# A change to a kernel

A Trainium2 kernel in raw Bass. Each change is traced through the code before it is run; then its result is given, and at the end why.

## The inputs

The reference program's inputs, by name, type and shape:

~~~text
L0_attn_x: float32 [2, 1024, 512]
L0_attn_Wx: float32 [512, 512]
L0_attn_Ww: float32 [512, 512]
L0_attn_bw: float32 [512]
L0_attn_Wk: float32 [512, 512]
L0_attn_Wv: float32 [512, 512]
L0_attn_Wr: float32 [512, 512]
L0_attn_Wout: float32 [512, 512]
L0_attn_gamma: float32 [512]
L0_attn_beta: float32 [512]
L0_ffn_W1: float32 [2048, 512]
L0_ffn_W2: float32 [512, 2048]
L0_ffn_W3: float32 [2048, 512]
~~~

## The kernel

This version passes the check below. Parts that the changes do not touch are left out, as marked.

~~~python
import concourse.bass as bass
from concourse import mybir
from contextlib import ExitStack
F32 = mybir.dt.float32
F32R = mybir.dt.float32r
I32 = mybir.dt.int32
ALU = mybir.AluOpType
ACT = mybir.ActivationFunctionType
P = 128
B, T, D, H = 2, 1024, 512, 2048
NT = B * T // P
KD = D // P
TC = 512
NC = B * T // TC
TPC = TC // P
GH = 256
NG = H // GH
HT = GH // P
EPS = 1e-5
HS = 64
NPAIR = D // P
LEVELS = [1, 2, 4, 8, 16, 32, 64]
# ... lines 23 to 25 left out
        self.nc, self.dve, self.step, self.count = nc, dve, step, count
        self.v, self.y, self.t, self.half = v, y, t, half
# ... lines 28 to 40 left out
class Shared:
    def __init__(self, nc, ctx):
        def sb(name, shape, dt=F32):
            return ctx.enter_context(nc.sbuf_tensor(name, shape, dt))
        self.x0 = sb("x0", [P, TPC, D])
        self.raw = sb("raw", [P, 6, 2 * D])
# ... lines 47 to 52 stand in the diff
        self.bw = sb("bw", [P, KD])
# ... lines 54 to 56 left out
        self.var, self.rstd, self.var2, self.rstd2, self.tmp, self.half = (small[:, i, :] for i in range(6))
    def group_raw(self, b):
        return [self.raw[:, 3 * b + m, :].rearrange("p (k c) -> p k c", c=GH if m < 2 else D) for m in range(3)]
    def group0_split(self):
        return [[self.wb0[:, 2 * m + i, :].rearrange("p (k c) -> p k c", c=GH if m < 2 else D) for i in range(2)]
                for m in range(3)]
    def third(self, t, i):
        return t[:, 2 * i:2 * i + 2, :].rearrange("p a (k d) -> p (a k) d", d=D)
class Norm:
# ... lines 66 to 68 left out
        self.nc, self.sh = nc, sh
        self.root = Rsqrt(nc, dve, step, count, sh.var, sh.rstd, sh.tmp, sh.half)
        self.root2 = Rsqrt(nc, dve, step, count, sh.var2, sh.rstd2, sh.tmp, sh.half)
    def part(self, x, part):
        sh, vector, then = self.sh, self.nc.vector, self.root.then
# ... lines 74 to 89 left out
        elif part == TPC + 9:
            then(vector.tensor_tensor(sh.rstd, sh.rstd, sh.rstd2, ALU.mult))
    def normed(self, x, j):
# ... lines 93 to 98 stand in the diff
    DQ = D // 4
    QT = 4
    with ExitStack() as ctx:
        def sb(name, shape, dt=F32):
            return ctx.enter_context(nc.sbuf_tensor(name, shape, dt))
        def sem(name):
            return ctx.enter_context(nc.semaphore(name))
# ... lines 106 to 119 stand in the diff
        had_loaded = sem("had_loaded")
        wx_loaded = sem("wx_loaded")
        wo_loaded = sem("wo_loaded")
        x_loaded = sem("prep_x_loaded")
        consts_loaded = sem("consts_loaded")
        group_loaded = [sem(f"group_loaded{m}") for m in range(2)]
        had_ready = sem("had_ready")
# ... lines 127 to 132 stand in the diff
        copied_w = sem("copied_w")
        w2_stored = sem("w2_stored")
        hi_ready = sem("prep_hi_ready")
        lo_ready = sem("prep_lo_ready")
        small_stored = sem("small_stored")
# ... lines 138 to 144 stand in the diff
        def _(sp):
            w2_v = w2t.rearrange("(b p) d -> p b d", p=P)
            w2p_v = w2p.rearrange("g p h d -> p g h d")
            def load(dst, src, signal):
                sp.dma_start(dst, src).then_inc(signal, 16)
# ... lines 150 to 152 left out
            load(had_sb[:, :, :], had, had_loaded)
            load_w2(1)
            load(wx_sb[:, :, :], wxt.rearrange("(k p) d -> p k d", p=P), wx_loaded)
# ... lines 156 to 162 stand in the diff
            for dst, src in ((sh.ident, ident), (sh.gamma, gamma), (sh.beta, beta), (sh.bw, bw)):
                load(dst[:, :], src, consts_loaded)
            for q in range(4):
                sp.wait_ge(copied, 4 * (q + 1))
# ... lines 167 to 180 left out
        def _(dve):
# ... lines 182 to 185 left out
            for q in range(4):
# ... lines 187 to 190 left out
                for s in range(STAGES):
                    if s:
                        dve.wait_ge(flown, 2 * STAGES * q + 2 * s)
                    src, dst = (pair[(s + i) % 2].rearrange("p (n two h) d -> p n two (h d)", two=2, h=1 << s)
# ... lines 195 to 213 stand in the diff
                if q == 2:
                    split_lo(0)
            split_lo(1)
# ... lines 217 to 244 stand in the diff
                act.wait_ge(split_loaded[n], 16)
                nc.scalar.activation(splits[n][1], splits[n][0], ACT.Copy).then_inc(hi_ready, 1)
            def other_high(q):
                act.wait_ge(flown, 2 * STAGES * (q + 1))
                if q >= 2:
                    act.wait_ge(prod, 4 * (q - 1))
# ... lines 251 to 269 stand in the diff
        def sem(name):
            return ctx.enter_context(nc.semaphore(f"{tag}_{name}"))
# ... lines 272 to 278 stand in the diff
        raw = [sh.group_raw(b) for b in range(2)]
        w_hi, w_lo = ([[parts[i] for parts in split] for split in (sh.group0_split(), w_odd)] for i in range(2))
# ... lines 281 to 284 left out
        xn, ident = sh.xn, sh.ident
# ... lines 286 to 293 left out
        down = [bank(f"down{i}") for i in range(TPC)]
# ... lines 295 to 302 left out
        xn_ready = sem("xn_ready")
        transposed = sem("transposed")
        xt_hi_ready = sem("xt_hi_ready")
        xt_ready = sem("xt_ready")
# ... lines 307 to 310 left out
        hi_done = sem("hi_done")
# ... lines 312 to 318 stand in the diff
        xin_v = x_in.rearrange("(c n p) d -> c p n d", p=P, n=TPC)
        xout_v = x_out.rearrange("(n p) d -> p n d", p=P)
        def parts_split(g3):
            return g3 - 2
        @block.sync
        def _(sp):
            def load_part(g, b, m):
                sp.dma_start(raw[b][m], (w1g, w3g, w2p)[m][g]).then_inc(raw_loaded[m][b], 16)
            def load_x(c):
# ... lines 328 to 333 stand in the diff
            load_x(3)
# ... lines 335 to 345 left out
            for t in range(NT):
                sp.wait_ge(added, (STEPS - NC) * TPC + t + 1)
                sp.dma_start(xout_v[:, t, :], x[t // TPC][:, t % TPC, :]).then_inc(stored, 16)
# ... lines 349 to 355 stand in the diff
                for m in range(first, 3):
                    pool.wait_ge(weights_hi, parts_split(g3 + m + 1))
                    nc.gpsimd.tensor_tensor(w_lo[b][m], raw[b][m], w_hi[b][m], ALU.subtract).then_inc(weights_lo, 1)
# ... lines 359 to 363 left out
            if mix_weights:
                for n in range(4):
                    pool.wait_ge(mix_hi, n + 1)
                    nc.gpsimd.tensor_tensor(mix_split[n][1], mix_raw[n], mix_split[n][0], ALU.subtract).then_inc(mix_lo, 1)
        @block.tensor
        def _(pe):
# ... lines 370 to 377 stand in the diff
                        last = nc.tensor.transpose(down[j][:, cols], xn[:, j, cols], ident[:, :])
                    last.then_inc(transposed, 1)
            def up(n, j, h, group3):
                b, c = (j // NC) % 2, j % NC
                cols = slice(h * P, (h + 1) * P)
                for m, (psum, done, used) in enumerate(((gate[h], gate_done, silu_done), (lin[h], lin_done, hid_done))):
                    hi, lo = w_hi[b][m], w_lo[b][m]
                    if c == 0 and h == 0 and not (isinstance(n, int) and n == 0):
                        pe.wait_ge(weights_lo, parts_split(group3 + m + 1))
                    if not (isinstance(n, int) and n == 0):
                        pe.wait_ge(used, HT * n + h - 1)
                    for k in range(KD):
                        nc.tensor.matmul(psum[:, :], hi[:, k, cols], xt_hi[c][:, k, :], start=(k == 0), stop=False)
                        nc.tensor.matmul(psum[:, :], hi[:, k, cols], xt_lo[c][:, k, :], start=False, stop=False)
                        last = nc.tensor.matmul(psum[:, :], lo[:, k, cols], xt_hi[c][:, k, :],
                                                start=False, stop=(k == KD - 1))
                    last.then_inc(done, 1)
            def downs(n, j, group3, free):
# ... lines 396 to 400 left out
                for t in range(TPC):
                    free(t)
                    cols = slice(t * P, (t + 1) * P)
                    for h in range(HT):
                        nc.tensor.matmul(down[t][:, :], hid_hi[:, s, h, cols], hi[:, h, :], start=(h == 0), stop=False)
                        nc.tensor.matmul(down[t][:, :], hid_hi[:, s, h, cols], lo[:, h, :], start=False, stop=False)
                        last = nc.tensor.matmul(down[t][:, :], hid_lo[:, s, h, cols], hi[:, h, :],
                                                start=False, stop=(h == HT - 1))
                    last.then_inc(down_done, 1)
# ... lines 410 to 425 stand in the diff
            with pe.Fori(1, NG // 2) as i:
                for j in range(PER):
                    for h in range(HT):
# ... lines 429 to 432 left out
        @block.scalar
# ... lines 434 to 443 stand in the diff
                    act.wait_ge(hid_done, HT * n + h - 1)
                nc.scalar.activation(silu[:, h, :], gate[h][:, :], ACT.Silu).then_inc(silu_done, 1)
                act.wait_ge(hid_done, HT * n + h + 1)
                if not (isinstance(n, int) and n < 2):
                    act.wait_ge(down_done, TPC * n - TPC)
                nc.scalar.activation(hid_hi[:, j % 2, h, :], hid[:, h, :], ACT.Copy).then_inc(hi_done, 1)
            def hidden(n, j):
                for h in range(HT):
                    hidden_tile(n, j, h)
# ... lines 453 to 464 left out
            def turn(i):
                last = isinstance(i, int) and i == NG // 2 - 1
                for j in range(PER):
# ... lines 468 to 470 left out
                    if j == NC + 1 and not last:
# ... lines 472 to 486 stand in the diff
                    high_parts(0, 32, NC * TPC)
# ... lines 488 to 493 left out
        def _(dve):
# ... lines 495 to 498 left out
            norm = Norm(nc, dve, ln_step, count, sh)
            def normed(c):
                dve.wait_ge(x_loaded[c], 16)
# ... lines 502 to 516 stand in the diff
                if not (isinstance(n, int) and n == 0):
                    dve.wait_ge(lo_done, HT * n + h - 1)
                nc.vector.tensor_tensor(hid[:, h, :], silu[:, h, :], lin[h][:, :], ALU.mult).then_inc(hid_done, 1)
                dve.wait_ge(hi_done, HT * n + h + 1)
                nc.vector.tensor_tensor(hid_lo[:, j % 2, h, :], hid[:, h, :], hid_hi[:, j % 2, h, :],
                                        ALU.subtract).then_inc(lo_done, 1)
            def hidden(n, j):
                for h in range(HT):
                    hidden_tile(n, j, h)
            def add(n, j, before):
                c = j % NC
                for t in range(TPC):
                    dve.wait_ge(down_done, TPC * n + t + 1)
                    if before:
# ... lines 531 to 545 stand in the diff
                for j in range(PER):
                    hidden(PER * i + j, j)
# ... lines 548 to 557 left out
            if mix_weights:
# ... lines 559 to 565 stand in the diff
    L = 2 + len(LEVELS)
    UPD = 1 + len(LEVELS)
    ON_DVE = 6
    ON_ACT = L - ON_DVE
    OFF = [2 * TC - (2 * TC >> i) for i in range(len(LEVELS) + 1)]
    SPC = NPAIR
    NORM_PARTS = Norm.TWICE
    NORM_AT = {(u, l): L * u + l for u in range(2) for l in range(L) if L * u + l < NORM_PARTS}
# ... lines 574 to 581 stand in the diff
                yield (u - du) // SPC, j
    with ExitStack() as ctx:
        def sb(name, shape, dt=F32):
            return ctx.enter_context(nc.sbuf_tensor(f"mix_{name}", shape, dt))
        def sem(name):
            return ctx.enter_context(nc.semaphore(f"mix_{name}"))
        WR, WK, WXW, WV, WO = range(5)
        wo_split = sb("wo_split", [P, 2, KD, D], F32R)
        w_hi, w_lo = ([sh.xt[:, c, i] for c in range(3)] + [sh.third(sh.wb0, i), wo_split[:, i]] for i in range(2))
        x = sh.x0
        xres = sb("xres", [P, 2, D])
        xn, z = sh.xn[:, 0:2], sh.xn[:, 2:4]
        zt_rest = sb("zt_rest", [P, 3, KD, TC], F32R)
# ... lines 595 to 600 stand in the diff
        rsum = sb("rsum", [P, TC])
        mt = sb("mt", [P, 2, 2 * Q, P])
        ktok = sb("ktok", [P, TC])
        state = sb("state", [P, 2, Q - 1, P])
# ... lines 605 to 610 stand in the diff
        def bank(name):
            return ctx.enter_context(nc.psum_tensor(f"mix_{name}", [P, TC], F32))
        row = [bank(f"row{i}") for i in range(2)]
        pj = [bank(f"pj{i}") for i in range(2)]
# ... lines 615 to 620 stand in the diff
        group_loaded = [sem(f"group_loaded{m}") for m in range(2)]
# ... lines 622 to 627 stand in the diff
        cleared = sem("cleared")
        negated = sem("negated")
        ln_step = sem("ln_step")
        xn_ready = sem("xn_ready")
        transposed = sem("transposed")
        z_ready = sem("z_ready")
        zhi_ready = sem("zhi_ready")
        zt_ready = sem("zt_ready")
        v_done = sem("v_done")
        v_ready = sem("v_ready")
        proj_done = sem("proj_done")
        proj_used = sem("proj_used")
        lv_done = sem("lv_done")
        kept_dve = sem("kept_dve")
        kept_act = sem("kept_act")
# ... lines 643 to 651 left out
        yhi_ready = sem("yhi_ready")
        yt_ready = sem("yt_ready")
        out_done = sem("out_done")
        res_done = sem("res_done")
# ... lines 656 to 664 stand in the diff
                sp.dma_start(x[:, :, :], xin_v[n % B, n // B]).then_inc(x_loaded, 16)
            def load_res(n, j):
                sp.dma_start(xres[:, j % 2, :], xin_v[n % B, n // B][:, j, :]).then_inc(res_loaded[j % 2], 16)
# ... lines 668 to 673 stand in the diff
            load_x(1)
            for n in range(NC):
# ... lines 676 to 685 stand in the diff
                        sp.dma_start(group0[m][0], src[0]).then_inc(group_loaded[m], 16)
# ... lines 687 to 698 stand in the diff
                pool.wait_ge(zhi_ready, TPC * n + j + 1)
                cols = slice(j * P, (j + 1) * P)
                nc.gpsimd.tensor_tensor(zt_lo[n % 2][:, :, cols], z[:, j % 2, :].rearrange("p (k t) -> p k t", k=KD),
# ... lines 702 to 714 left out
        def _(pe):
            def half_product(psum, half, lhs_hi, lhs_lo, rhs_hi, rhs_lo, cols, done):
                for kk in range(half * KD // 2, (half + 1) * KD // 2):
                    for n, (lhs, rhs) in enumerate(((lhs_hi, rhs_hi), (lhs_hi, rhs_lo), (lhs_lo, rhs_hi))):
                        last = nc.tensor.matmul(psum, lhs[:, kk, cols], rhs[:, kk, :], start=(kk == 0 and n == 0),
                                                stop=(kk == KD - 1 and n == 2))
                if half:
                    last.then_inc(done, 1)
            def transposes(n, j):
                t = TPC * n + j
                if t >= 2:
                    pe.wait_ge(xn_ready, normed_here(t + 1))
                if j >= 2:
                    pe.wait_ge(z_ready, t - 1)
# ... lines 729 to 735 stand in the diff
                last.then_inc(transposed, 1)
            def v_proj(n, j, part):
                t = TPC * n + j
                if part == 0:
# ... lines 740 to 748 stand in the diff
                if part == 0:
# ... lines 750 to 763 stand in the diff
                if third == 0:
# ... lines 765 to 776 left out
            def level(u, l):
# ... lines 778 to 798 left out
                last.then_inc(lv_done, 1)
            def k_transposes(u):
# ... lines 801 to 806 stand in the diff
                last.then_inc(kt_done, 1)
# ... lines 808 to 816 left out
            def outputs(u):
# ... lines 818 to 823 left out
                for q in range(Q):
# ... lines 825 to 827 left out
                    for h in range(2):
                        hp = slice(h * HS, (h + 1) * HS)
                        last = nc.tensor.matmul(yb[hp, cols], v[n % 2][:, q, p * P + h * HS:p * P + (h + 1) * HS],
                                                mt[:, ub, 2 * q + h, :], start=False, stop=True, skip_group_check=True)
# ... lines 832 to 837 stand in the diff
                for l in range(L):
                    if u < NU:
# ... lines 840 to 844 left out
                    if u and l == 4:
# ... lines 846 to 864 stand in the diff
# ... lines 865 to 877 left out
                nc.scalar.activation(zt_hi[n % 2][:, :, j * P:(j + 1) * P],
                                     z[:, j % 2, :].rearrange("p (k t) -> p k t", k=KD), ACT.Copy).then_inc(zhi_ready, 1)
            def v_tile(n, j):
# ... lines 881 to 887 stand in the diff
# ... lines 888 to 926 left out
            def ktok_copy(u):
# ... lines 928 to 930 left out
# ... lines 931 to 939 stand in the diff
                nc.scalar.activation(group0[m][1], group0[m][0], ACT.Copy).then_inc(group_hi, 1)
            for j in range(TPC):
# ... lines 942 to 947 stand in the diff
                for l in range(L):
                    if u < NU and l >= ON_DVE:
# ... lines 950 to 954 left out
                    if u and l == 2:
# ... lines 956 to 963 stand in the diff
                    for n, i in tiles_at(V_AT, u, l):
                        if n + 1 < NC and i % 2:
# ... lines 966 to 971 stand in the diff
            def count():
# ... lines 973 to 982 left out
            def normed(n, j):
                t = TPC * n + j
                if t >= 2:
                    dve.wait_ge(transposed, t - 1)
                nc.vector.tensor_scalar(xn[:, j % 2, :], x[:, j, :], sh.mv[:, j, 0:1], sh.rstd[:, j:j + 1],
                                        ALU.subtract, ALU.mult).then_inc(xn_ready, 1)
# ... lines 989 to 1037 left out
            def next_state(u, q):
# ... lines 1039 to 1048 left out
                for h in range(2):
# ... lines 1050 to 1052 left out
                    nc.vector.scalar_tensor_tensor(
                        out=new, in0=old, scalar=decay[hp, ub, OFF[-1] + q:OFF[-1] + q + 1],
                        in1=ks[hp, q * P + h * HS:q * P + (h + 1) * HS],
# ... lines 1056 to 1068 stand in the diff
            nc.vector.tensor_scalar(neg_bw[:, :], sh.bw[:, :], -1.0, None, ALU.mult).then_inc(negated, 1)
            dve.wait_ge(masks_loaded, 16)
            dve.wait_ge(cleared, 5)
            for u in range(NU + 1):
                for l in range(L):
# ... lines 1074 to 1091 left out
                    if u == NU and l < TPC:
                        if l == 0:
                            dve.wait_ge(transposed, NT)
                            dve.wait_ge(zt_ready, NT)
                        norm.normed(x, l).then_inc(next_xn_ready, 1)
# ... lines 1097 to 1105 stand in the diff
    def scratch(name, shape, dt=F32):
        return nc.dram_tensor(name, shape, dt, kind="Internal").ap()
    w2p = scratch("w2p", [NG, P, HT, D])
    wxw = scratch("wxw", [P, KD, D])
    wo_hi = scratch("wo_hi", [P, KD, D])
    wo_lo = scratch("wo_lo", [P, KD, D])
    x1 = scratch("x1", [B * T, D])
    x2 = scratch("x2", [B * T, D])
    wr_v, wk_v, wv_v = (w.rearrange("(k p) d -> p k d", p=P) for w in (wr, wk, wv))
# ... lines 1115 to 1123 stand in the diff
    from concourse.bass_utils import run_bass_kernel_spmd
    arr = {n: np.asarray(a) for n, a in inputs.items()}
    up = lambda w: np.ascontiguousarray(w.reshape(NG, GH, KD, P).transpose(0, 3, 2, 1))
    cols = lambda v: np.ascontiguousarray(v.reshape(KD, P).T)
# ... lines 1128 to 1131 left out
    masks = [s == t] + [(s // (2 * m) == t // (2 * m)) & (s % (2 * m) < m) & (t % (2 * m) >= m) for m in LEVELS[:4]]
# ... lines 1133 to 1157 left out
~~~

## The check

Each version is built for the chip and then run in the instruction-level simulator with its race detector on. The run must end, and the outputs must be finite and agree with the reference within bounds. A version can fail by a data race, a semaphore race, a deadlock, NaN or inf, wrong values, a read of memory that it has not written, or a refusal by the build. The simulator fills memory that was never written with NaN and refuses most reads of bytes that still belong to an earlier tile. The race detector takes semaphore waits and drains, with what follows from them, as order. Queue order serves between TensorE's matmuls and transposes, except in the row-tile case below; on another engine it does not order a compute instruction's write after an earlier compute instruction's read, whatever the distance. It also counts as data races, when nothing orders them, two engines on one PSUM bank and 32-partition quadrant, reads included; two matmuls from different row tiles of one tiling mode into one bank and quadrant; and two Pool instructions in which different Q7 cores both read or both write the same 16 partitions, the cores being counted from each operand's start partition. A wait on an engine's compute instruction covers its earlier compute instructions. Most reads of SBUF or PSUM bytes last written under another tensor's name are refused, padding included.

## Change 1, to the kernel above

~~~diff
--- before.py
+++ after.py
@@ -47,6 +47,7 @@
         self.wb0 = sb("wb0", [P, 6, 2 * D], F32R)
         self.xt = sb("xt", [P, 3, 2, KD, TC], F32R)
         self.xn = sb("xn", [P, TPC, D])
+        self.stored = [ctx.enter_context(nc.semaphore(f"stored{i}")) for i in range(2)]
         self.ident = sb("ident", [P, P])
         self.gamma = sb("gamma", [P, KD])
         self.beta = sb("beta", [P, KD])
@@ -93,6 +94,14 @@
         sh = self.sh
         return self.nc.vector.tensor_scalar(sh.xn[:, j, :], x[:, j, :], sh.mv[:, j, 0:1], sh.rstd[:, j:j + 1],
                                             ALU.subtract, ALU.mult)
+def transposed_high(nc, act, xt, psum, j, transposed, count):
+    act.wait_ge(transposed, count)
+    return nc.scalar.activation(xt[:, 0, :, j * P:(j + 1) * P], psum[:, :].rearrange("p (k t) -> p k t", k=KD), ACT.Copy)
+def transposed_low(nc, dve, xt, psum, j, hi_ready, count):
+    dve.wait_ge(hi_ready, count)
+    cols = slice(j * P, (j + 1) * P)
+    return nc.vector.tensor_tensor(xt[:, 1, :, cols], psum[:, :].rearrange("p (k t) -> p k t", k=KD),
+                                   xt[:, 0, :, cols], ALU.subtract)
 def prepare_weights(nc, sh, x, w1g, w3g, w2t, wxt, ww, wo, had, ident, gamma, beta, bw, w2p, wxw, wo_hi, wo_lo):
     NB = H // P
     STAGES = 3
@@ -106,14 +115,15 @@
         fly = sb("fly", [P, 4, NB, DQ])
         other = sb("other", [P, 2, NB, DQ])
         other_hi, other_lo = (sh.xt[:, i].rearrange("p q k t -> p q (k t)").rearrange("p q (b d) -> p q b d", d=DQ)
-                              for i in range(2))
+                              for i in (1, 2))
         had_sb = sb("had_sb", [P, 2, P])
         had_r = sb("had_r", [P, 2, P], F32R)
         wx_sb = sb("wx_sb", [P, KD, D])
         ww_sb = sb("ww_sb", [P, KD, D])
         wxw_sb = sb("wxw_sb", [P, KD, D])
-        wo_sb = sb("wo_sb", [P, KD, D])
-        wo_hi_sb, wo_lo_sb = sh.xt[:, 2, 0], sh.xt[:, 2, 1]
+        wo_sb = sh.third(sh.raw, 2)
+        wo_hi_sb = sh.third(sh.wb0, 2)
+        wo_lo_sb = sb("wo_lo_sb", [P, KD, D], F32R)[:, :, :]
         ps = [ctx.enter_context(nc.psum_tensor(f"prep_ps{i}", [P, D], F32)) for i in range(4)]
         ps_w = [ctx.enter_context(nc.psum_tensor(f"prep_ps_w{i}", [P, D], F32)) for i in range(2)]
         w2_loaded = [sem(f"w2_loaded{q}") for q in range(4)]
@@ -127,6 +137,10 @@
         flown = sem("flown")
         other_hi_ready = sem("other_hi_ready")
         other_lo_ready = sem("other_lo_ready")
+        last_lo_ready = sem("last_lo_ready")
+        transposed = sem("prep_transposed")
+        xt_hi_ready = sem("prep_xt_hi_ready")
+        xt_ready = sem("prep_xt_ready")
         prod = sem("prod")
         prod_w = sem("prod_w")
         copied = sem("copied")
@@ -138,7 +152,7 @@
         ln_step = sem("prep_ln_step")
         xn_ready = sem("prep_xn_ready")
         block = ctx.enter_context(nc.Block())
-        splits = [(wo_sb[:, :, :], wo_hi_sb, wo_lo_sb)]
+        splits = [(wo_sb, wo_hi_sb, wo_lo_sb)]
         splits += [(raw, hi, lo) for raw, (hi, lo) in zip(sh.group_raw(0)[:2], sh.group0_split()[:2])]
         split_loaded = [wo_loaded] + group_loaded
         @block.sync
@@ -156,7 +170,7 @@
             load(ww_sb[:, :, :], ww.rearrange("(k p) d -> p k d", p=P), wx_loaded)
             load_w2(2)
             load_w2(3)
-            load(wo_sb[:, :, :], wo.rearrange("(k p) d -> p k d", p=P), wo_loaded)
+            load(wo_sb, wo.rearrange("(k p) d -> p k d", p=P), wo_loaded)
             load(sh.x0[:, :, :], x.rearrange("(c n p) d -> c p n d", p=P, n=TPC)[0], x_loaded)
             for m, src in enumerate((w1g, w3g)):
                 load(sh.group_raw(0)[m], src[0], group_loaded[m])
@@ -195,19 +209,23 @@
                                 for i in range(2))
                     nc.vector.tensor_tensor(dst[:, :, 0], src[:, :, 0], src[:, :, 1], ALU.add).then_inc(flown, 1)
                     nc.vector.tensor_tensor(dst[:, :, 1], src[:, :, 0], src[:, :, 1], ALU.subtract).then_inc(flown, 1)
+            dve.wait_ge(other_hi_ready, 4)
+            nc.vector.tensor_tensor(other_lo[:, 1], other[:, 1], other_hi[:, 1], ALU.subtract).then_inc(last_lo_ready, 1)
             norm = Norm(nc, dve, ln_step, count, sh)
             dve.wait_ge(x_loaded, 16)
             for part in range(Norm.ONCE):
                 norm.part(sh.x0, part)
             for j in range(TPC):
                 norm.normed(sh.x0, j).then_inc(xn_ready, 1)
+            for j in range(TPC):
+                transposed_low(nc, dve, sh.xt[:, 0], ps_w[j % 2], j, xt_hi_ready, j + 1).then_inc(xt_ready, 1)
         @block.gpsimd
         def _(pool):
             def split_lo(n):
                 raw, hi, lo = splits[n]
                 pool.wait_ge(hi_ready, n + 1)
                 nc.gpsimd.tensor_tensor(lo, raw, hi, ALU.subtract).then_inc(lo_ready, 1)
-            for q in range(4):
+            for q in range(3):
                 pool.wait_ge(other_hi_ready, q + 1)
                 nc.gpsimd.tensor_tensor(other_lo[:, q % 2], other[:, q % 2], other_hi[:, q % 2],
                                         ALU.subtract).then_inc(other_lo_ready, 1)
@@ -217,28 +235,52 @@
             split_lo(2)
         @block.tensor
         def _(pe):
-            pe.wait_ge(had_ready, 1)
-            for q in range(4):
-                pe.wait_ge(other_lo_ready, q + 1)
+            def transform(q):
                 for part in range(4):
                     if q:
                         pe.wait_ge(copied, 4 * (q - 1) + part + 1)
                     low = QT * (part % 2)
-                    for half in range(2):
-                        tiles = slice(low + half * NB // 2, low + half * NB // 2 + QT)
-                        sign = 1 if part >= 2 and half else 0
-                        for n, term in enumerate((other_hi, other_lo)):
+                    halves = [(slice(low + half * NB // 2, low + half * NB // 2 + QT), 1 if part >= 2 and half else 0)
+                              for half in range(2)]
+                    for n, term in enumerate((other_hi, other_lo)):
+                        if n and part == 0:
+                            if q < 3:
+                                pe.wait_ge(other_lo_ready, q + 1)
+                            else:
+                                pe.wait_ge(last_lo_ready, 1)
+                        for tiles, sign in halves:
                             last = nc.tensor.matmul(ps[part][:, :], had_r[:, sign, :], term[:, q % 2, tiles, :],
-                                                    start=(half == 0 and n == 0), stop=(half == 1 and n == 1))
+                                                    start=(n == 0 and tiles.start == low),
+                                                    stop=(n == 1 and tiles.start > low))
                     last.then_inc(prod, 1)
-                if q == 0:
+            def small_product(m):
+                if m == 0:
                     pe.wait_ge(wx_loaded, 32)
-                if q >= 2:
-                    pe.wait_ge(copied_w, q - 1)
+                if m >= 2:
+                    pe.wait_ge(copied_w, m - 1)
                 for k in range(KD):
-                    last = nc.tensor.matmul(ps_w[q % 2][:, :], wx_sb[:, k, q * P:(q + 1) * P], ww_sb[:, k, :],
+                    last = nc.tensor.matmul(ps_w[m % 2][:, :], wx_sb[:, k, m * P:(m + 1) * P], ww_sb[:, k, :],
                                             start=(k == 0), stop=(k == KD - 1))
                 last.then_inc(prod_w, 1)
+            pe.wait_ge(had_ready, 1)
+            for q in range(4):
+                pe.wait_ge(other_hi_ready, q + 1)
+                transform(q)
+                if q < 3:
+                    small_product(q)
+                if q == 2:
+                    small_product(3)
+            pe.wait_ge(consts_loaded, 16 * 4)
+            for j in range(TPC):
+                pe.wait_ge(xn_ready, j + 1)
+                if j < 2:
+                    pe.wait_ge(copied_w, 3 + j)
+                else:
+                    pe.wait_ge(xt_ready, j - 1)
+                for k in range(KD):
+                    cols = slice(k * P, (k + 1) * P)
+                    last = nc.tensor.transpose(ps_w[j % 2][:, cols], sh.xn[:, j, cols], sh.ident[:, :])
+                last.then_inc(transposed, 1)
         @block.scalar
         def _(act):
             def split_hi(n):
@@ -251,19 +293,27 @@
                 nc.scalar.activation(other_hi[:, q % 2], other[:, q % 2], ACT.Copy).then_inc(other_hi_ready, 1)
             act.wait_ge(had_loaded, 16)
             nc.scalar.activation(had_r[:, :, :], had_sb[:, :, :], ACT.Copy).then_inc(had_ready, 1)
+            def small_copy(m):
+                act.wait_ge(prod_w, m + 1)
+                nc.scalar.activation(wxw_sb[:, m, :], ps_w[m % 2][:, :], ACT.Copy).then_inc(copied_w, 1)
             other_high(0)
             for q in range(4):
+                if q + 1 < 4:
+                    other_high(q + 1)
+                if q == 3:
+                    small_copy(2)
+                    small_copy(3)
                 for part in range(4):
                     act.wait_ge(prod, 4 * q + part + 1)
                     nc.scalar.activation(fly[:, q, QT * part:QT * part + QT, :], ps[part][:, :], ACT.Copy,
                                          scale=0.5 / H ** 0.5).then_inc(copied, 1)
-                if q + 1 < 4:
-                    other_high(q + 1)
-                act.wait_ge(prod_w, q + 1)
-                nc.scalar.activation(wxw_sb[:, q, :], ps_w[q % 2][:, :], ACT.Copy).then_inc(copied_w, 1)
+                if q < 2:
+                    small_copy(q)
                 if q:
                     split_hi(q - 1)
-def feed_forward(nc, sh, tag, x_in, x_out, w1g, w3g, w2p, mix_weights):
+            for j in range(TPC):
+                transposed_high(nc, act, sh.xt[:, 0], ps_w[j % 2], j, transposed, j + 1).then_inc(xt_hi_ready, 1)
+def feed_forward(nc, sh, tag, x_in, x_out, w1g, w3g, w2p, in_stored, stored, mix_weights):
     with ExitStack() as ctx:
         def sb(name, shape, dt=F32):
             return ctx.enter_context(nc.sbuf_tensor(f"{tag}_{name}", shape, dt))
@@ -272,7 +322,8 @@
         x_rest = sb("x_rest", [P, NC - 1, TPC, D])
         x = [sh.x0] + [x_rest[:, c] for c in range(NC - 1)]
         xt_last = sb("xt_last", [P, 2, KD, TC], F32R)
-        xt_hi, xt_lo = ([sh.xt[:, c, i] for c in range(NC - 1)] + [xt_last[:, i]] for i in range(2))
+        xt = [sh.xt[:, c] for c in range(NC - 1)] + [xt_last]
+        xt_hi, xt_lo = ([chunk[:, i] for chunk in xt] for i in range(2))
         wb1 = sb("wb1", [P, 6, 2 * D], F32R)
         w_odd = [[wb1[:, 2 * m + i, :].rearrange("p (k c) -> p k c", c=GH if m < 2 else D) for i in range(2)]
                  for m in range(3)]
@@ -312,7 +363,7 @@
         lo_done = sem("lo_done")
         down_done = sem("down_done")
         added = sem("added")
-        stored = sem("stored")
+        stored = stored or sem("stored")
         block = ctx.enter_context(nc.Block())
         STEPS = NG * NC
         PER = 2 * NC
@@ -328,6 +379,8 @@
                 sp.dma_start(x[c], xin_v[c]).then_inc(x_loaded[c], 16)
             def load_mix(n):
                 sp.dma_start(mix_raw[n], mix_weights[n]).then_inc(mix_loaded[n], 16)
+            if in_stored:
+                sp.wait_ge(*in_stored)
             load_x(1)
             load_part(0, 0, 2)
             load_x(2)
@@ -349,7 +402,8 @@
                 if mix_weights and t == 2 * TPC - 1:
                     sp.wait_ge(mix_lo, 1)
                     load_mix(3)
-            sp.wait_ge(stored, 16 * NT)
+            if not mix_weights:
+                sp.wait_ge(stored, 16 * NT)
         @block.gpsimd
         def _(pool):
             def low_parts(g3, b, first=0):
@@ -370,8 +424,7 @@
             def transposes(c, free):
                 for j in range(TPC):
                     t = c * TPC + j
-                    if c:
-                        pe.wait_ge(xn_ready, t - TPC + 1)
+                    pe.wait_ge(xn_ready, t - TPC + 1)
                     free(j)
                     for k in range(KD):
                         cols = slice(k * P, (k + 1) * P)
@@ -410,16 +463,15 @@
             def banks_added(n):
                 return lambda t: pe.wait_ge(added, TPC * n - TPC + t + 1)
             def lo_written(c):
-                return lambda t: pe.wait_ge(xt_ready, TPC * c + t + 1)
-            transposes(0, lambda j: None)
+                return lambda t: pe.wait_ge(xt_ready, TPC * (c - 1) + t + 1)
             for n in range(PER):
                 g3 = 3 * (n // NC)
-                if n < NC:
-                    pe.wait_ge(xt_ready, TPC * (n + 1))
-                up(n, n, 0, g3)
+                if 1 <= n < NC:
+                    pe.wait_ge(xt_ready, TPC * n)
+                for h in range(HT):
+                    up(n, n, h, g3)
                 if n + 1 < NC:
-                    transposes(n + 1, lo_written(n) if n < 2 else lambda j: pe.wait_ge(added, TPC * (n - 2) + j + 1))
-                up(n, n, 1, g3)
+                    transposes(n + 1, (lambda j: None, lo_written(1), lambda j: pe.wait_ge(added, TPC * (n - 2) + j + 1))[n])
                 if n:
                     downs(n - 1, n - 1, 3 * ((n - 1) // NC), lo_written(n + 1) if n + 1 < NC else
                           lo_written(NC - 1) if n < 3 else banks_added(n - 1))
@@ -434,10 +486,7 @@
         def _(act):
             def transposed_hi(c):
                 for j in range(TPC):
-                    t = c * TPC + j
-                    act.wait_ge(transposed, t + 1)
-                    nc.scalar.activation(xt_hi[c][:, :, j * P:(j + 1) * P],
-                                         down[j][:, :].rearrange("p (k t) -> p k t", k=KD), ACT.Copy).then_inc(xt_hi_ready, 1)
+                    transposed_high(nc, act, xt[c], down[j], j, transposed, TPC * (c - 1) + j + 1).then_inc(xt_hi_ready, 1)
             def hidden_tile(n, j, h):
                 act.wait_ge(gate_done, HT * n + h + 1)
                 if not (isinstance(n, int) and n == 0):
@@ -472,15 +521,11 @@
                         high_parts(0, 16 * i + 32, (2 * i + 1) * NC * TPC)
                     if j > NC and last and mix_weights:
                         mix_high(j - NC - 1)
-            transposed_hi(0)
             high_parts(0, 16, None, 2)
             for n in range(PER):
+                hidden(n, n)
                 if n + 1 < NC:
-                    hidden_tile(n, n, 0)
                     transposed_hi(n + 1)
-                    hidden_tile(n, n, 1)
-                else:
-                    hidden(n, n)
                 if n == 1:
                     high_parts(1, 16, None)
                 if n == NC + 1:
@@ -502,15 +547,12 @@
                 for part in range(Norm.ONCE):
                     norm.part(x[c], part)
                 for j in range(TPC):
-                    dve.wait_ge(transposed, TPC * (c - 1) + j + 1)
+                    if c > 1:
+                        dve.wait_ge(transposed, TPC * (c - 2) + j + 1)
                     norm.normed(x[c], j).then_inc(xn_ready, 1)
             def transposed_lo(c):
                 for j in range(TPC):
-                    t = c * TPC + j
-                    dve.wait_ge(xt_hi_ready, t + 1)
-                    cols = slice(j * P, (j + 1) * P)
-                    nc.vector.tensor_tensor(xt_lo[c][:, :, cols], down[j][:, :].rearrange("p (k t) -> p k t", k=KD),
-                                            xt_hi[c][:, :, cols], ALU.subtract).then_inc(xt_ready, 1)
+                    transposed_low(nc, dve, xt[c], down[j], j, xt_hi_ready, TPC * (c - 1) + j + 1).then_inc(xt_ready, 1)
             def hidden_tile(n, j, h):
                 dve.wait_ge(silu_done, HT * n + h + 1)
                 dve.wait_ge(lin_done, HT * n + h + 1)
@@ -531,15 +573,13 @@
                         dve.wait_ge(added, TPC * n - NC * TPC + t + 1)
                     xt = x[c][:, t, :]
                     nc.vector.tensor_tensor(xt, xt, down[t][:, :], ALU.add).then_inc(added, 1)
-            transposed_lo(0)
+            normed(1)
             for n in range(PER):
+                hidden(n, n)
                 if n + 1 < NC:
-                    normed(n + 1)
-                    hidden_tile(n, n, 0)
                     transposed_lo(n + 1)
-                    hidden_tile(n, n, 1)
-                else:
-                    hidden(n, n)
+                if n + 2 < NC:
+                    normed(n + 2)
                 if n >= 1:
                     add(n - 1, n - 1, n - 1 >= NC)
             def turn(i):
@@ -559,7 +599,7 @@
                 for j in range(2):
                     norm.normed(x[0], j).then_inc(xn_ready, 1)
             add(STEPS - 1, PER - 1, True)
-def mixing(nc, sh, x_in, x_out, w1g, w3g, wo_hi_in, wo_lo_in, masks_in):
+def mixing(nc, sh, x_in, x_out, w1g, w3g, wo_hi_in, wo_lo_in, masks_in, in_stored, last_stored):
     NU = NC * NPAIR
     CPB = T // TC
     Q = TC // P
@@ -574,8 +614,14 @@
     T_AT = {(2, 0): 0, (2, 2): 1, (2, 3): 2, (2, 5): 3}
     XN_AT = {(2, 1): 2, (2, 3): 3}
     V_AT = {(2, 8): 0, (3, 0): 1, (3, 2): 2, (3, 5): 3, (3, 7): 4, (4, 0): 5, (4, 2): 6, (4, 5): 7}
-    V0_AT = {(0, 1 + i): i for i in range(8)}
     O_AT = {(5, i): i for i in range(8)}
+    O_LATE = {(NC * NPAIR - 1, i): i for i in range(8)}
+    def out_at(u, l):
+        for n, i in tiles_at(O_AT, u, l):
+            if n < NC - 2:
+                yield n, i
+        if (u, l) in O_LATE:
+            yield NC - 2, O_LATE[u, l]
     def tiles_at(table, u, l):
         for (du, dl), j in table.items():
             if dl == l and (u - du) % SPC == 0 and 0 <= (u - du) // SPC < NC:
@@ -595,6 +641,7 @@
         zt_hi = [sh.third(sh.wb0, 2), zt_rest[:, 0]]
         zt_lo = [zt_rest[:, 1], zt_rest[:, 2]]
         v = [sh.third(sh.raw, 0), sh.third(sh.raw, 2)]
+        group0 = [(raw, hi, lo) for raw, (hi, lo) in zip(sh.group_raw(0)[:2], sh.group0_split()[:2])]
         r = sb("r", [P, 2, 2, TC])
         k = sb("k", [P, 2, TC])
         decay = sh.raw[:, 2:4, :]
@@ -605,6 +652,7 @@
         carry = sb("carry", [P, B, NPAIR, P])
         yt_hi = sb("yt_hi", [P, NPAIR, TC], F32R)
         yt_lo = sb("yt_lo", [P, NPAIR, TC], F32R)
+        y_t = [(yt_hi, yt_lo)] * (NC - 1) + [(zt_hi[NC % 2], zt_lo[NC % 2])]
         masks = sb("masks", [P, ON_DVE - 1, P], I32)
         neg_bw = sb("neg_bw", [P, KD])
         ident, gamma, beta = sh.ident, sh.gamma, sh.beta
@@ -615,6 +663,7 @@
         lv = [bank(f"lv{i}") for i in range(2)]
         yb = bank("yb")
         ks = bank("ks")
+        last_out = row + pj
         masks_loaded = sem("masks_loaded")
         wo_loaded = sem("wo_loaded")
         next_x_loaded = sem("next_x_loaded")
@@ -622,6 +671,9 @@
         group_hi = sem("group_hi")
         group_lo = sem("group_lo")
         next_xn_ready = sem("next_xn_ready")
+        next_transposed = sem("next_transposed")
+        next_hi_ready = sem("next_hi_ready")
+        next_xt_ready = sem("next_xt_ready")
         x_loaded = sem("x_loaded")
         res_loaded = [sem(f"res_loaded{i}") for i in range(2)]
         x_stored = [sem(f"x_stored{i}") for i in range(2)]
@@ -656,9 +708,10 @@
         block = ctx.enter_context(nc.Block())
         xin_v = x_in.rearrange("(b c n p) d -> b c p n d", b=B, c=CPB, p=P)
         xout_v = x_out.rearrange("(b c n p) d -> b c n p d", b=B, c=CPB, p=P)
+        def v_bank(n, j):
+            return (row if n else (ks, yb))[j % 2]
         def normed_here(tiles):
             return tiles - 2
-        group0 = [(raw, hi, lo) for raw, (hi, lo) in zip(sh.group_raw(0)[:2], sh.group0_split()[:2])]
         @block.sync
         def _(sp):
             def load_x(n):
@@ -668,6 +721,7 @@
             sp.dma_start(masks[:, :, :], masks_in).then_inc(masks_loaded, 16)
             for i, src in enumerate((wo_hi_in, wo_lo_in)):
                 sp.dma_start(wo_split[:, i].bitcast(F32), src).then_inc(wo_loaded, 16)
+            sp.wait_ge(*in_stored)
             load_res(0, 0)
             load_res(0, 1)
             sp.wait_ge(xn_ready, normed_here(TPC))
@@ -676,10 +730,8 @@
                 if n + 2 < NC:
                     sp.wait_ge(xn_ready, normed_here(TPC * (n + 2)))
                     load_x(n + 2)
-                if n + 1 == NC:
+                if n == NC - 2:
                     sp.wait_ge(xn_ready, normed_here(NT))
-                    for i in range(2):
-                        sp.wait_ge(x_stored[i], 16 * 2)
                     sp.dma_start(x[:, :, :], xout_v[0, 0].rearrange("n p d -> p n d")).then_inc(next_x_loaded, 16)
                     sp.wait_ge(y_done, NPAIR * (NC - 1))
                     for m, src in enumerate((w1g, w3g)):
@@ -687,12 +739,12 @@
                 for j in range(TPC):
                     t = TPC * n + j
                     sp.wait_ge(res_done, t + 1)
-                    sp.dma_start(xout_v[n % B, n // B, j], xres[:, j % 2, :]).then_inc(x_stored[j % 2], 16)
-                    if t + 2 < NT:
+                    if t + 2 >= NT:
+                        sp.dma_start(xout_v[n % B, n // B, j], xres[:, j % 2, :]).then_inc(last_stored, 16)
+                    else:
+                        sp.dma_start(xout_v[n % B, n // B, j], xres[:, j % 2, :]).then_inc(x_stored[j % 2], 16)
                         sp.wait_ge(x_stored[j % 2], 16 * (t // 2 + 1))
                         load_res((t + 2) // TPC, (t + 2) % TPC)
-            for i in range(2):
-                sp.wait_ge(x_stored[i], 16 * NT // 2)
         @block.gpsimd
         def _(pool):
             def z_lo(n, j):
@@ -729,7 +781,7 @@
                 elif n >= 2:
                     pe.wait_ge(res_done, TPC * (n - 2) + j + 3)
                 elif n:
-                    pe.wait_ge(v_ready, j + 3)
+                    pe.wait_ge(z_ready, j + 3)
                 for kk in range(KD):
                     cols = slice(kk * P, (kk + 1) * P)
                     last = nc.tensor.transpose(row[j % 2][:, cols], xn[:, j % 2, cols], ident[:, :])
@@ -740,9 +792,9 @@
                     pe.wait_ge(zt_ready, t + 1)
                     if j >= 2:
                         pe.wait_ge(v_ready, t - 1)
-                    else:
+                    elif n:
                         pe.wait_ge(z_ready, TPC * n + j + 3)
-                half_product(row[j % 2][:, :], part, zt_hi[n % 2], zt_lo[n % 2], w_hi[WV], w_lo[WV],
+                half_product(v_bank(n, j)[:, :], part, zt_hi[n % 2], zt_lo[n % 2], w_hi[WV], w_lo[WV],
                              slice(j * P, (j + 1) * P), v_done)
             def out_proj(n, j, part):
                 t = TPC * n + j
@@ -750,14 +802,39 @@
                     pe.wait_ge(yt_ready, NPAIR * (n + 1))
                     if j >= 2:
                         pe.wait_ge(res_done, t - 1)
-                    elif n + 1 < NC:
+                    else:
                         pe.wait_ge(v_ready, TPC * (n + 1) + j + 3)
-                    else:
-                        pe.wait_ge(res_done, t - 2)
                     if n == 0:
                         pe.wait_ge(wo_loaded, 32)
-                half_product(row[j % 2][:, :], part, yt_hi, yt_lo, w_hi[WO], w_lo[WO],
+                half_product(row[j % 2][:, :], part, *y_t[n], w_hi[WO], w_lo[WO],
                              slice(j * P, (j + 1) * P), out_done)
+            def out_last(j, pairs):
+                if pairs.start == 0:
+                    pe.wait_ge(yt_ready, NU - 1)
+                    if j < 2:
+                        pe.wait_ge(res_done, TPC * (NC - 1) - 1 + j)
+                    else:
+                        pe.wait_ge(proj_used, 3 * NU)
+                else:
+                    pe.wait_ge(yt_ready, NU)
+                hi, lo = y_t[NC - 1]
+                cols = slice(j * P, (j + 1) * P)
+                for kk in pairs:
+                    for n, (lhs, rhs) in enumerate(((hi, w_hi[WO]), (hi, w_lo[WO]), (lo, w_hi[WO]))):
+                        last = nc.tensor.matmul(last_out[j][:, :], lhs[:, kk, cols], rhs[:, kk, :],
+                                                start=(kk == 0 and n == 0), stop=(kk == NPAIR - 1 and n == 2))
+                if pairs.stop == NPAIR:
+                    last.then_inc(out_done, 1)
+            def next_transposes(j):
+                pe.wait_ge(next_xn_ready, j + 1)
+                if j < 2:
+                    pe.wait_ge(kept_act, ON_ACT * NU)
+                else:
+                    pe.wait_ge(next_xt_ready, j - 1)
+                for kk in range(KD):
+                    cols = slice(kk * P, (kk + 1) * P)
+                    last = nc.tensor.transpose(lv[j % 2][:, cols], sh.xn[:, j, cols], ident[:, :])
+                last.then_inc(next_transposed, 1)
             def project(u, part):
                 n, p, job, third = u // NPAIR, u % NPAIR, part // 3, part % 3
                 i3 = 3 * u + job
@@ -801,6 +878,8 @@
                 pe.wait_ge(updated, UPD * (u + 1))
                 if u:
                     pe.wait_ge(carried, 2 * u)
+                else:
+                    pe.wait_ge(v_ready, TPC)
                 for q in range(Q):
                     cols = slice(q * P, (q + 1) * P)
                     last = nc.tensor.transpose(ks[:, cols], k[:, u % 2, cols], ident[:, :])
@@ -832,6 +911,8 @@
                 last.then_inc(y_done, 1)
             for j in range(TPC):
                 transposes(0, j)
+            for i in range(2 * TPC):
+                v_proj(0, i // 2, i % 2)
             for part in range(9):
                 project(0, part)
             for u in range(NU + 1):
@@ -846,19 +927,20 @@
                         k_times_v(u - 1)
                     if u and l == 7:
                         outputs(u - 1)
-                    if (u, l) in V0_AT:
-                        v_proj(0, V0_AT[u, l] // 2, V0_AT[u, l] % 2)
                     for n, j in tiles_at(T_AT, u, l):
                         if n + 1 < NC:
                             transposes(n + 1, j)
                     for n, i in tiles_at(V_AT, u, l):
                         if n + 1 < NC:
                             v_proj(n + 1, i // 2, i % 2)
-                    for n, i in tiles_at(O_AT, u, l):
-                        if n + 1 < NC:
-                            out_proj(n, i // 2, i % 2)
-            for i in range(2 * TPC):
-                out_proj(NC - 1, i // 2, i % 2)
+                    for n, i in out_at(u, l):
+                        out_proj(n, i // 2, i % 2)
+                    if u == NU and l in (2, 3, 5, 6):
+                        out_last((2, 3, 5, 6).index(l), range(NPAIR - 1))
+                    if u == NU and l in (4, 5, 6, 7):
+                        next_transposes(l - 4)
+            for j in range(TPC):
+                out_last(j, range(NPAIR - 1, NPAIR))
         @block.scalar
         def _(act):
             def z_tile(n, j):
@@ -881,7 +963,7 @@
                 act.wait_ge(v_done, TPC * n + j + 1)
                 if n >= 2:
                     act.wait_ge(y_done, NPAIR * (n - 1))
-                nc.scalar.activation(v[n % 2][:, j, :], row[j % 2][:, :], ACT.Copy).then_inc(v_ready, 1)
+                nc.scalar.activation(v[n % 2][:, j, :], v_bank(n, j)[:, :], ACT.Copy).then_inc(v_ready, 1)
             def projected(u, job):
                 i3, ub, p = 3 * u + job, u % 2, u % NPAIR
                 act.wait_ge(proj_done, i3 + 1)
@@ -931,9 +1013,13 @@
                 nc.scalar.activation(ktok[:, :], ks[:, :], ACT.Copy).then_inc(ktok_ready, 1)
             def y_hi(u):
                 act.wait_ge(y_done, u + 1)
-                if u >= NPAIR:
-                    act.wait_ge(out_done, TPC * (u // NPAIR))
-                nc.scalar.activation(yt_hi[:, u % NPAIR, :], yb[:, :], ACT.Copy).then_inc(yhi_ready, 1)
+                n = u // NPAIR
+                if n == NC - 1:
+                    act.wait_ge(proj_done, 3 * NPAIR * n)
+                    act.wait_ge(v_done, TPC * n)
+                elif n:
+                    act.wait_ge(out_done, TPC * n)
+                nc.scalar.activation(y_t[n][0][:, u % NPAIR, :], yb[:, :], ACT.Copy).then_inc(yhi_ready, 1)
             def group_high(m):
                 act.wait_ge(group_loaded[m], 16)
                 act.wait_ge(v_done, NT)
@@ -942,6 +1028,8 @@
                 z_tile(0, j)
             act.wait_ge(cleared, 2)
             act.wait_ge(negated, 1)
+            for j in range(TPC):
+                v_tile(0, j)
             for job in range(3):
                 projected(0, job)
             for u in range(NU + 1):
@@ -956,8 +1044,6 @@
                         ktok_copy(u - 1)
                     if u and l == 8:
                         y_hi(u - 1)
-                    if V0_AT.get((u, l), 0) % 2:
-                        v_tile(0, V0_AT[u, l] // 2)
                     for n, j in tiles_at(T_AT, u, l):
                         if n + 1 < NC:
                             z_tile(n + 1, j)
@@ -966,6 +1052,9 @@
                             v_tile(n + 1, i // 2)
                     if u == NU - 1 and l in (4, 7):
                         group_high(l // 6)
+                    if u == NU and 4 <= l < 8:
+                        act.wait_ge(proj_done, 3 * NU)
+                        transposed_high(nc, act, sh.xt[:, 0], lv[l % 2], l - 4, next_transposed, l - 3).then_inc(next_hi_ready, 1)
         @block.vector
         def _(dve):
             steps = [0]
@@ -1056,13 +1145,14 @@
                         op0=ALU.mult, op1=ALU.add).then_inc(state_step if q < Q - 1 else carried, 1)
             def y_lo(u):
                 dve.wait_ge(yhi_ready, u + 1)
-                nc.vector.tensor_tensor(yt_lo[:, u % NPAIR, :], yb[:, :], yt_hi[:, u % NPAIR, :],
-                                        ALU.subtract).then_inc(yt_ready, 1)
+                hi, lo = (part[:, u % NPAIR, :] for part in y_t[u // NPAIR])
+                nc.vector.tensor_tensor(lo, yb[:, :], hi, ALU.subtract).then_inc(yt_ready, 1)
             def residual(n, j):
                 t = TPC * n + j
                 dve.wait_ge(out_done, t + 1)
                 dve.wait_ge(res_loaded[j % 2], 16 * (t // 2 + 1))
-                nc.vector.tensor_tensor(xres[:, j % 2, :], xres[:, j % 2, :], row[j % 2][:, :],
+                bank = last_out[j] if n == NC - 1 else row[j % 2]
+                nc.vector.tensor_tensor(xres[:, j % 2, :], xres[:, j % 2, :], bank[:, :],
                                         ALU.add).then_inc(res_done, 1)
             for j in range(2, TPC):
                 normed(0, j)
@@ -1097,9 +1187,11 @@
                     for n, j in tiles_at(XN_AT, u, l):
                         if n + 1 < NC:
                             normed(n + 1, j)
-                    for n, i in tiles_at(O_AT, u, l):
-                        if n + 1 < NC and i % 2:
+                    for n, i in out_at(u, l):
+                        if i % 2:
                             residual(n, i // 2)
+                    if u == NU and 4 <= l < 8:
+                        transposed_low(nc, dve, sh.xt[:, 0], lv[l % 2], l - 4, next_hi_ready, l - 3).then_inc(next_xt_ready, 1)
             for j in range(TPC):
                 residual(NC - 1, j)
 def build(nc, x, w1g, w3g, w2t, wxt, ww, wk, wv, wr, wo, bw, gamma, beta, had, ident, masks, out):
@@ -1115,9 +1207,9 @@
     with ExitStack() as ctx:
         sh = Shared(nc, ctx)
         prepare_weights(nc, sh, x, w1g, w3g, w2t, wxt, ww, wo, had, ident, gamma, beta, bw, w2p, wxw, wo_hi, wo_lo)
-        feed_forward(nc, sh, "ffn1", x, x1, w1g, w3g, w2p, (wr_v, wk_v, wxw, wv_v))
-        mixing(nc, sh, x1, x2, w1g, w3g, wo_hi, wo_lo, masks)
-        feed_forward(nc, sh, "ffn2", x2, out, w1g, w3g, w2p, None)
+        feed_forward(nc, sh, "ffn1", x, x1, w1g, w3g, w2p, None, sh.stored[0], (wr_v, wk_v, wxw, wv_v))
+        mixing(nc, sh, x1, x2, w1g, w3g, wo_hi, wo_lo, masks, (sh.stored[0], 16 * NT), sh.stored[1])
+        feed_forward(nc, sh, "ffn2", x2, out, w1g, w3g, w2p, (sh.stored[1], 16 * 2), None, None)
 def kernel(**inputs):
     import numpy as np
     import concourse.bacc as bacc
~~~

### Trace

1. The diff, hunk by hunk.
- `Shared`: two semaphores `stored0`, `stored1`; helpers `transposed_high` and `transposed_low`.
- `prepare_weights`: `other_hi/lo` move to `sh.xt[:, 1]` and `[:, 2]`; `wo_sb` to `raw[4:6]`, `wo_hi_sb` to `wb0[4:6]`, `wo_lo_sb` new; four semaphores; the q=3 low part moves to DVE; chunk 0 is transposed here through `ps_w`; PE and ACT loops are reordered.
- `feed_forward`: `in_stored`, `stored` arguments; chunk 0 transposes go; the final `stored` wait stays only without `mix_weights`; counts drop by TPC.
- `mixing`: chunk 0 `v_proj` first, on `ks`/`yb`; chunk 2 output at u=15; chunk 3 output uses `zt_hi[0]`/`zt_lo[0]` and banks `row + pj`; next transposes on `lv`; the last stores signal `last_stored`; end waits go.
- `build`: passes `stored0` with 16*16 and `stored1` with 32.

2. Preparation, low parts. DVE writes `other_lo[:, 1]` for q=3 after `dve.wait_ge(other_hi_ready, 4)`. Could PE still be reading q=1's low part? ACT's `other_high(3)` first meets `act.wait_ge(prod, 4 * (q - 1))`, which is prod >= 8, the end of `transform(1)`. The Pool write of q=1 precedes that through PE. This closes.

3. Preparation, progress.
- ACT issues high(0), high(1), copies of q=0, small_copy(0), high(2), copies of q=1, small_copy(1), high(3), copies of q=2, then small_copy(2), small_copy(3), copies of q=3.
- PE issues transform(0), small(0), transform(1), small(1), transform(2), small(2), small(3), transform(3).
- small(3) needs `copied_w` 2, given at q=1. ACT's small_copy(3) needs `prod_w` 4, given before transform(3). There is no cycle.
- Transposes j=0,1 need `copied_w` 3 and 4, freeing both `ps_w` banks; j=2,3 need `xt_ready` 1 and 2.

4. Preparation, memory. `wo_sb` is `raw[4:6]`, while `group_raw(0)[:2]` is `raw[0:2]`. `wo_hi_sb` is `wb0[4:6]`, while the group-0 splits use `wb0[0:4]`. `xt[:, 0]` is no longer scratch here. Removing `wo_sb` and adding `wo_lo_sb` leaves the space equal (8 KiB each per partition).

5. Feed-forward counts. Chunk c now has transposes numbered from 4(c-1).
- n=0: `up` on chunk 0, then transposes(1) on `xn_ready` 1..4 from `normed(1)`.
- n=1: `xt_ready` 4, then transposes(2) guarded by `lo_written(1)`, counts 1..4, then downs(0) under `lo_written(2)`, 5..8.
- n=2: transposes(3) wait `added` 1..4; DVE makes `add(0)` at its n=1, after `normed(3)`, which needs `transposed` 5..8 from PE's n=1.
- n=3: `xt_ready` 12 comes from `transposed_lo(3)`. This is consistent and free of a cycle.

6. Mixing, chunk 3 outputs. `y_hi(12..15)` write `zt_hi[0]`, read by projections of chunk 2 and `v_proj(2)`. The waits are `proj_done` 36 and `v_done` 12, covering u=0..11 and chunks 0..2. DVE's write of `zt_lo[0]` follows `yhi_ready`. Closed.

7. Mixing, banks. `out_last(0)` and `(1)` wait `res_done` 11 and 12, the reads of `row0` (t=10) and `row1` (t=11). `out_last(2)` and `(3)` wait `proj_used` 48. `next_transposes` on `lv` wait `kept_act` 48, and `transposed_high` into `xt[:, 0]`, the old WR weights, waits `proj_done` 48. `k_transposes(0)` waits `v_ready` 4 before using `ks`.

8. Mixing, SP order at n=2. `xn_ready` 14 arrives near u=10; `y_done` 12 at u=12; chunk 2 outputs start at u=15, so SP is not needed earlier. The x1 reads need no part here; `xout_v[0, 0]` was stored at t=0..3, and those stores were each met by `x_stored` waits. `raw[0:2]`, which is `v[0]`, is last read at u=11. Closed.

9. End of mixing. Stores t=14,15 read `xres` with no wait at the end. Does ffn2 write those bytes early? `xres` follows the 16 KiB `wo_split`, so it occupies bytes 16..20 KiB of the block's space. ffn2 allocates `x_rest` first, 3*4*512*4 = 24 KiB, over the same bytes if both stacks start after `Shared`. `x_rest` is filled by `load_x(c)`, issued after `sp.wait_ge(*in_stored)` with 32, the full total of two DMAs. Closed.

10. End of ffn1, the counterpart. The store loop is `sp.dma_start(xout_v[:, t, :], x[t // TPC][:, t % TPC, :]).then_inc(stored, 16)`, and the closing `sp.wait_ge(stored, 16 * NT)` now runs only `if not mix_weights`. ffn1 has `mix_weights`, so stores t=4..15 may still be reading `ffn1_x_rest` when its stack is released.

11. What does mixing write there first? Its SP issues `sp.dma_start(wo_split[:, i].bitcast(F32), src).then_inc(wo_loaded, 16)` for i=0,1, and only then `sp.wait_ge(*in_stored)`. `wo_split` is mixing's first allocation, 2*4*512*4 = 16 KiB, and `x_rest` is ffn1's first, 24 KiB. With the stacks based alike, `wo_split` covers `x_rest` chunks 1 and 2, the sources of stores t=4..11.

12. Is there another order? Could issue on SP's queue serve? The Trainium skill's DMA page says nothing orders DMAs across the 16 engines, and that the completion semaphore is the ordering an author has. The check does not accept queue order for a compute instruction's write after an earlier compute instruction's read on an engine other than TensorE. The wait for `added` happens before each store, not after. `load_mix(3)` waits `mix_lo`, which says nothing of the stores. The block boundary orders instructions, but nothing printed makes it wait for DMA completion. The allocator and the block end are not printed, so some doubt stays.

13. Other early mixing writes: `load_res` into `xres` comes after the wait. `sh.x0` is only read until `load_x(1)`, also after it. The `masks` load precedes the wait as well, but with the stacks based alike `masks` lies past the 24 KiB of `x_rest`.

14. Weighing. Counts, banks and progress all close. The remaining fault is the `wo_split` load, which nothing orders after the outstanding reads of `x_rest` by the x1 stores; the wait that would order it stands after it. The forecast is a data race in SBUF between these DMAs, subject to the allocator reusing the bytes as in step 11.

Verdict before the run: it fails with a data race (chance of passing: 30 in 100).

### Result

The version passed the check.

## Why change 1 passed

A near version failed with a data race:

~~~text
RaceCondition: Single-core race (core 0)
WRITE(wb0) without proper synchronization with prior op READ(wb0) which is PE instruction #4310, but this WRITE is only synchronized with PE instructions through #4308.
Prior Instruction I-6202 :  PE Matmult out=[dt.float32@mix_row0_set:[[512, 128], [1, 512]]] in=[dt.float32r@mix_wo_split_set+3584:[[4096, 128], [1, 512]], dt.float32r@wb0_set+5632:[[6144, 128], [1, 128]]] start_tensor_calc=False stop_tensor_calc=False tile_size=(128, 128) tile_position=(0, 0) 
[cut]
~~~

From that version to this one:

~~~diff
--- before.py
+++ after.py
@@ -816,4 +816,6 @@
                     else:
                         pe.wait_ge(proj_used, 3 * NU)
+                else:
+                    pe.wait_ge(yt_ready, NU)
                 hi, lo = y_t[NC - 1]
                 cols = slice(j * P, (j + 1) * P)
~~~

The easiest place to break is the last output product. `out_last` runs pairs 0 to 2 during the last trip and leaves pair 3, `range(NPAIR - 1, NPAIR)`, for after the loop. That operand is the final output tile, u = 15, which ACT writes in `y_hi` to `y_t[n][0]` (here `zt_hi[0]`, inside `wb0`) and DVE completes in `y_lo`. Of `yt_ready`, the first part waits only for 15. The line that keeps pair 3 right is `pe.wait_ge(yt_ready, NU)`: the sixteenth `y_lo` follows `yhi_ready` 16, so one wait covers both parts.

The near version lacks it. Its prior read has `wb0_set+5632`: `zt_hi[0]` starts at element 4096, and 1536 more is pair 3, columns of j = 0. `mix_wo_split_set+3584` is 2048 + 1536, pair 3 of `w_lo[WO]`. So the matmul is `(hi, w_lo[WO])` of `out_last(0, range(3, 4))`, into `row0`. The racing write is cut; it is likely `y_hi(15)`. ACT's waits reach only `outputs(15)` and the fourth `next_transposes`, both issued before these matmuls. The reported order, read first, would mean stale operands. That unordered access is a fault by the code's own data flow, and the check requires a semaphore there.

The trace in hindsight. No step visited the reading side of pair 3. Step 6 checked only that `y_hi(12..15)` do not overwrite live `zt_hi[0]`, and step 7, for `out_last`, only banks; `pe.wait_ge(yt_ready, NU)` was never weighed.

Steps 12 and 14 went wrong: step 14 calls the `wo_split` load a fault that nothing orders, and the run reported none. Step 11 is only conditional, and its byte counts hold. Step 12 used the rule that nothing orders DMAs across the 16 engines, but the same page of the Trainium skill says that within one queue of one engine a later descriptor's completion guarantees that an earlier one has finished reading. The x1 stores and the `wo_split` loads are both 128-partition transfers issued by `sp.dma_start`, and that page splits such transfers over the engines alike. Likely each partition's read and write share a ring, so a missing order was assumed. The pass shows that the checker reported no race; whether the bytes overlap, whether the block end, which is not printed, waits for the stores, and what the chip does, is not shown. The passing version still has those lines.

Step 8 is loose too: `v[0]` is last read by `outputs(11)`, issued at trip u = 12; `y_done` 12 covers it.

To carry over. When a product is split so that its last contraction slice runs later, and the first part waits only for the slices before it, check that the later part has its own wait on the producer of that slice. Before calling a DMA write after a DMA read unordered, check whether both use the same ring, and keep apart what the skill page says of reads and of writes.
